# A change to a kernel

A Trainium2 kernel in raw Bass. Each change is traced through the code before it is run; then its result is given, and at the end why.

## The inputs

From the reference program:

~~~python
kernel_name = 'mk_prb_d1_jaxref_r8_40f6f4'
~~~

The reference program's inputs, by name, type and shape:

~~~text
L0_attn_x: float32 [2, 1024, 256]
L0_attn_Wq: float32 [256, 256]
L0_attn_Wk: float32 [64, 256]
L0_attn_Wv: float32 [64, 256]
L0_attn_Wo: float32 [256, 256]
L0_ffn_router_w: float32 [256, 8]
L0_ffn_shared_gate: float32 [256, 256]
L0_ffn_shared_up: float32 [256, 256]
L0_ffn_shared_down: float32 [256, 256]
L0_ffn_w_gate: float32 [8, 256, 128]
L0_ffn_w_up: float32 [8, 256, 128]
L0_ffn_w_down: float32 [8, 128, 256]
~~~

## The kernel

This version passes the check below. Parts that the changes do not touch are left out, as marked.

~~~python
from contextlib import ExitStack
import numpy as np
import concourse.bass as bass
from concourse import mybir
ALU = mybir.AluOpType
ACT = mybir.ActivationFunctionType
AX = mybir.AxisListType
F32 = mybir.dt.float32
BF16 = mybir.dt.bfloat16
P = 128
B, S, E = 2, 1024, 256
H, KV = 32, 8
D = E // H
REP = H // KV
N = B * S
KE = E // P
BLK = 512
NBLK = N // BLK
TB = BLK // P
NT = N // P
EXP = 8
FT = 2 + EXP
EPS = 1e-5
HALF = D // 2
QPART = (0, 0, 0, 1, 2, 1)
KPART = (2, 1, 0, 0, 0, 1)
NP = len(QPART)
SR = NP * D
MR = 3
SH = 64
G = B * KV
KT = S // P
QH = S // BLK
STEPS = QH * KT
UNITS = REP * (S // P) * (S // BLK)
UPS = UNITS // STEPS
LEAD = 4
AHEAD = UNITS + LEAD * UPS
ROT = 4
LSTEPS = 2 * STEPS
TURNS = (G * STEPS - ROT) // LSTEPS
PSLOTS = 4
VW = 32
# ... lines 44 to 52 stand in the diff
    with ctx:
        def sb(name, shape, dt=F32):
            return ctx.enter_context(nc.sbuf_tensor(name, shape, dt))
        def sem(name):
            return ctx.enter_context(nc.semaphore(name))
        bank = [ctx.enter_context(nc.psum_tensor(f"bank{n}", [P, 2 * BLK], F32)) for n in range(4)]
        def pb(n):
            return bank[n // 2][:, (n % 2) * BLK:(n % 2 + 1) * BLK]
        q_stacks = nc.dram_tensor("q_stacks", (NP, G * REP * D, S), BF16).ap()
        k_stacks = nc.dram_tensor("k_stacks", (NP, G * D, S), BF16).ap()
        weights_by_expert = nc.dram_tensor("weights_by_expert", (EXP, N), F32).ap()
        max_rows = nc.dram_tensor("max_rows", (2, 2, 2, MR, S), BF16).ap()
        heads_out = nc.dram_tensor("heads_out", (G, REP, D + 1, S), F32).ap()
        res = sb("res", [P, NT, E])
        xn = sb("xn", [P, NT, E])
        xnT = sb("xnT", [P, KE, N])
# ... lines 69 to 78 stand in the diff
        mix = sb("mix", [P, EXP, FBLK])
        work = sb("work", [P, FT * FBLK + GU * 3 * FBLK])
        parts = sb("parts", [P, 2, 3, BLK], BF16)
        q1 = sb("q1", [P, 2, 2, S], BF16)
        k1 = sb("k1", [P, 2, S], BF16)
        q2 = sb("q2", [P, 2, 2, S], BF16)
        k2 = sb("k2", [P, 2, S], BF16)
# ... lines 86 to 95 left out
        comb = sb("comb", [P, EXP, NT])
        combT = sb("combT", [P, P])
        unit_max = sb("unit_max", [P, 2, UNITS])
        neg_max = sb("neg_max", [P, 2, UNITS // 2])
        neg_maxT = sb("neg_maxT", [REP * KT, P])
        neg_rest = sb("neg_rest", [REP * KT, P])
# ... lines 102 to 108 stand in the diff
        rope_a = [probs[:, n, 0:BLK] for n in range(2)]
        rope_b = [probs[:, n, BLK:2 * BLK] for n in range(2)]
        x_in = [sem(f"x_in{q}") for q in range(NBLK)]
        tables_in, w_qk_in, w_gu_in, w_dn_in = sem("tables_in"), sem("w_qk_in"), sem("w_gu_in"), sem("w_dn_in")
        w_o_in, w_vr_in = sem("w_o_in"), sem("w_vr_in")
        ident_in, tables_k_in, before_in = sem("ident_in"), sem("tables_k_in"), sem("before_in")
        filled = sem("filled")
# ... lines 116 to 118 left out
        qk_ready, qk_read, rope_sum = sem("qk_ready"), sem("qk_read"), sem("rope_sum")
        part1, rest1, part2, part3 = sem("part1"), sem("rest1"), sem("part2"), sem("part3")
        stacked = [sem(f"stacked{n}") for n in range(2)]
        vr_ready, vr_read = sem("vr_ready"), sem("vr_read")
# ... lines 123 to 126 left out
        gu_ready, gu_kept, gu_read, hid_steps, down_done, res_done = (
            sem("gu_ready"), sem("gu_kept"), sem("gu_read"), sem("hid_steps"), sem("down_done"), sem("res_done"))
        qk1_in = [sem(f"qk1_in{n}") for n in range(2)]
        qk2_in = [sem(f"qk2_in{n}") for n in range(2)]
        m_ready, m_done, neg_ready = sem("m_ready"), sem("m_done"), sem("neg_ready")
        s_ready, s_done = sem("s_ready"), sem("s_done")
        rest_done, parts_ready, rows_stored = sem("rest_done"), sem("parts_ready"), sem("rows_stored")
        rows_in = [sem(f"rows_in{n}") for n in range(2)]
        v_ready, pv_done, pv_read = sem("v_ready"), sem("pv_done"), sem("pv_read")
        heads_free = [sem(f"heads_free{n}") for n in range(2)]
        attn_in = [sem(f"attn_in{c}") for c in range(5)]
        den_done, attn_done, o_ready, o_done, out_sent = (
# ... lines 139 to 166 stand in the diff
            return 0 if g == 0 else entries(STEPS * g - LEAD) + 2
        def pair_entry(n):
            return entries(n // 2) + n % 2
        def unit_of(u):
            return u // 4 % KT, u // 2 % 2, u // 32 * 2 + u % 2
# ... lines 172 to 182 stand in the diff
            for t in range(ROT):
                one(t, 0)
            with eng.Fori(0, TURNS) as i:
                for t in range(ROT, ROT + LSTEPS):
# ... lines 187 to 194 stand in the diff
                    does[what](n)
        block = ctx.enter_context(nc.Block())
        @block.sync
        def _(sp):
            xv = x.rearrange("(t p) e -> p t e", p=P)
            at = P + EXP * EXP
            def load_x(q):
                sp.dma_start(res[:, q * TB:(q + 1) * TB, :], xv[:, q * TB:(q + 1) * TB, :]).then_inc(x_in[q], 16)
            load_x(0)
            sp.dma_start(w_qk[:, :, :, :], wqkv).then_inc(w_qk_in, 16)
# ... lines 205 to 209 left out
            sp.wait_ge(x_in[3], 16)
            sp.dma_start(w_gu[:, :, :, :, :], wgu).then_inc(w_gu_in, 16)
            sp.dma_start(w_dn[:, :, :], wdn).then_inc(w_dn_in, 16)
            sp.dma_start(w_o[:, :, :], wo).then_inc(w_o_in, 16)
            def store_parts(r):
                kind, a, q = ROPE[r]
                sp.wait_ge(part3, r + 1)
                for part in range(3):
                    js = [j for j in range(NP) if (QPART if kind == "q" else KPART)[j] == part]
                    js = slice(js[0], js[-1] + 1, js[1] - js[0] if len(js) > 1 else 1)
                    for half in range(1 if kind == "q" else 2):
# ... lines 221 to 229 left out
                        sp.dma_start(to.rearrange("j f s -> f j s"), src.unsqueeze(1).to_broadcast((rows, n, BLK))
                                     ).then_inc(stacked[r % 2], 16)
            def load_mix(blk):
                sp.dma_start(mix[:, :, :], weights_by_expert[:, bass.ds(blk * FBLK, FBLK)].unsqueeze(0).to_broadcast(
                    (P, EXP, FBLK))).then_inc(mix_in, 16)
            def comb_out(_):
                sp.wait_ge(comb_kept, 1)
# ... lines 237 to 251 stand in the diff
                    sp.dma_start(max_rows[n, h // 2, h % 2].rearrange("m (t p) -> t m p", p=P),
                                 neg_parts[h * KT:(h + 1) * KT, :, :]).then_inc(rows_stored, 16)
                sp.wait_ge(rows_stored, 16 * REP * (g + 1) + 32 * REP * i)
                for h in range(2):
                    sp.dma_start(q2[SH * h + SR:SH * h + SR + MR, n, :, :],
                                 max_rows[n, :, h].rearrange("a m s -> m a s")).then_inc(rows_in[n], 16)
            def send_heads(k, g_dyn, i):
                sp.wait_ge(pv_read, k + 1 + 4 * i)
                for j in range(REP):
                    sp.dma_start(heads_out.rearrange("g r d s -> (g r) d s")[
                        bass.ds(g_dyn * REP + j, 1), :, (k % 2) * BLK:(k % 2 + 1) * BLK].rearrange("o d s -> (o d) s"),
                        heads[32 * j:32 * j + D + 1, k % 2, :]).then_inc(heads_free[k % 2], 16)
            def load_heads(c):
                g0, g1, half = PIECES[c]
                for n in range(2):
                    if half is None or half == n:
                        sp.wait_ge(heads_free[n], 16 * REP * (g1 + 1))
                for k0 in range(g0, g1, KV // KE):
                    k1_ = min(g1, k0 + KV // KE)
                    a, b, rows, at = piece_place(k0, k1_, half)
                    src = heads_out.rearrange("g r d s -> (g r) d s")[k0 * REP:k1_ * REP, :, at]
                    to = slice(b * S + at.start, b * S + at.stop)
# ... lines 274 to 296 stand in the diff
                    if g + 1 < G:
                        sp.wait_ge(s_ready, entries(g * STEPS) + (2 * LSTEPS + 2) * i)
                        load_stacks(q2, k2, gd + 1, (g + 1) % 2, qk2_in[(g + 1) % 2])
                    if g + 2 < G:
                        sp.wait_ge(m_ready, UNITS * (g + 1) + 2 * UNITS * i)
                        load_stacks(q1, k1, gd + 2, g % 2, qk1_in[g % 2])
                if s == 11:
# ... lines 304 to 326 stand in the diff
            pool.memset(k2[:, :, :], 1.0).then_inc(filled, 1)
            pool.memset(v_now[:, :, :, :], 1.0).then_inc(filled, 1)
            pool.memset(zeros[:, :], 0.0).then_inc(filled, 1)
            def rope_add(r):
                pool.wait_ge(qk_read, 2 * (r + 1))
                pool.tensor_tensor(rope_a[r % 2], rope_a[r % 2], rope_b[r % 2], ALU.add).then_inc(rope_sum, 1)
            def third_part(r):
                pool.wait_ge(part2, r + 1)
# ... lines 335 to 341 stand in the diff
                pool.tensor_tensor(th, th, gate, ALU.mult).then_inc(hid_steps, 1)
# ... lines 343 to 350 stand in the diff
                        pool.wait_ge(mix_in, 16 * (blk + 1) + 16 * i)
                    pool.wait_ge(hid_steps, done + 3 + grow)
                    pool.tensor_tensor(hid[:, m, :], hid[:, m, :], mix[:, m - 2, :], ALU.mult).then_inc(hid_steps, 1)
            def values(g, n):
                v = v_all[:, :, :, :, :].rearrange("p b k t d -> p (b k) t d")[:, bass.ds(g, 1), :, :].rearrange(
                    "p o t d -> p (o t) d")
                pool.tensor_tensor(v_now[:, n, :, 0:D], v,
                                   zeros[:, 0:KT * D].rearrange("p (t d) -> p t d", t=KT), ALU.add).then_inc(v_ready, 1)
            def split_maxima(g, i):
                ent = turn_entry(g) + 1
                pool.wait_ge(s_done, ent + (2 * LSTEPS + 2) * i)
                if g > 0:
                    pool.wait_ge(rows_stored, 16 * REP * g + 32 * REP * i)
                pool.tensor_tensor(neg_parts[:, 0, :], neg_maxT[:, :], zeros[0:REP * KT, :], ALU.add
                                   ).then_inc(rest_done, 1)
                pool.wait_ge(rest_done, 3 * g + 1 + 6 * i)
                pool.tensor_tensor(neg_parts[:, 1, :], neg_maxT[:, :], neg_parts[:, 0, :], ALU.subtract
                                   ).then_inc(rest_done, 1)
                pool.tensor_tensor(neg_rest[:, :], neg_maxT[:, :], neg_parts[:, 0, :], ALU.subtract
                                   ).then_inc(rest_done, 1)
# ... lines 371 to 384 stand in the diff
                    if g >= 1:
                        pool.wait_ge(pv_done, STEPS * g + LSTEPS * i)
# ... lines 387 to 394 stand in the diff
            at = P + EXP * EXP
            act.dma_start(ident[:, :], tables[:, 0:P]).then_inc(ident_in, 16)
            act.dma_start(cos_sin[:, :, :], tables[:, at:at + 2 * S].rearrange("p (c s) -> p c s", c=2)
                          ).then_inc(tables_in, 16)
            act.dma_start(w_vr[:, :, :], wvr).then_inc(w_vr_in, 16)
            act.dma_start(before[:, :], tables[:, P:P + EXP * EXP]).then_inc(before_in, 16)
            def root(q):
# ... lines 402 to 404 left out
            def keep_turned(q):
                act.wait_ge(turned, 2 * q + 1)
                act.activation(xnT[:, 0, q * BLK:(q + 1) * BLK], pb(4), ACT.Copy).then_inc(turned_a, 1)
            def first_part(r):
                act.wait_ge(rope_sum, r + 1)
                if r >= 2:
                    act.wait_ge(stacked[r % 2], stored(r - 2))
                act.activation(parts[:, r % 2, 0, :], rope_a[r % 2], ACT.Copy).then_inc(part1, 1)
            def second_part(r):
                act.wait_ge(rest1, r + 1)
                act.activation(parts[:, r % 2, 1, :], rope_b[r % 2], ACT.Copy).then_inc(part2, 1)
            def keep_vr(q):
                act.wait_ge(vr_ready, q + 1)
                vr = pb(6)[:, 0:TB * (KV * D + EXP)].rearrange("p (t c) -> p t c", t=TB)
                b, t0 = q // QH, (q % QH) * TB
                act.activation(v_all[:, b, :, t0:t0 + TB, :].rearrange("p k t d -> p t k d"),
                               vr[:, :, 0:KV * D].rearrange("p t (k d) -> p t k d", k=KV), ACT.Copy
                               ).then_inc(vr_read, 1)
                act.activation(logits[:, q * TB:(q + 1) * TB, :], vr[:, :, KV * D:], ACT.Copy).then_inc(vr_read, 1)
            def router_exp(_):
                act.wait_ge(top_max, 1)
                act.activation(rt[:, 1, :, :], rt[:, 0, :, :], ACT.Exp).then_inc(top_exp, 1)
            def keep_comb(_):
                act.wait_ge(comb_turned, 1)
                act.activation(combT[:, :], pb(6)[:, 0:P], ACT.Copy).then_inc(comb_kept, 1)
# ... lines 430 to 454 stand in the diff
                act.activation(heads[:, k % 2, :], pb(6), ACT.Copy).then_inc(pv_read, 1)
            def one(t, i):
                g, s = t // STEPS, t % STEPS
                for n in (2 * t, 2 * t + 1):
                    act.wait_ge(s_ready, pair_entry(n) + 1 + (2 * LSTEPS + 2) * i)
                    if n % 2 == 0 and n >= PSLOTS:
# ... lines 461 to 468 stand in the diff
                    turned_maxima(g + 1, i)
            act.wait_ge(part3, ROPES)
            steps(act, one)
            keep_heads(2 * G - 1, 0)
        @block.vector
        def _(dve):
# ... lines 475 to 479 left out
            def norm(q):
                sl = slice(q * TB, (q + 1) * TB)
                dve.wait_ge(x_in[q], 16)
                for t in range(q * TB, (q + 1) * TB):
                    last = nc.vector.bn_stats(stats[:, t, :], res[:, t, :])
                link(last)
                for t in range(q * TB, (q + 1) * TB):
                    last = nc.vector.bn_aggr(mv[:, t, :], stats[:, t, :])
                link(last)
                nc.vector.tensor_scalar(ln[:, 0, sl], mv[:, sl, 1], EPS, None, ALU.add).then_inc(var_ready, 1)
# ... lines 490 to 498 left out
            def keep_turned(q):
# ... lines 500 to 518 left out
            def router(_):
                dve.wait_ge(vr_read, 2 * NBLK)
# ... lines 521 to 534 left out
                link(nc.vector.tensor_tensor(
                    rank[:, 1], rank[:, 1],
                    before[:, :].rearrange("p (o e j) -> p o e j", o=1, e=EXP).to_broadcast((P, NT, EXP, EXP)), ALU.mult))
                link(nc.vector.tensor_tensor(rank[:, 0], rank[:, 0], rank[:, 1], ALU.add))
                link(nc.vector.tensor_reduce(rt[:, 1, :, :], rank[:, 0], AX.X, ALU.add))
# ... lines 540 to 546 stand in the diff
                g, u = m // UNITS, m % UNITS
                qt, kh, h = unit_of(u)
                if u == 0 and g >= 2:
                    dve.wait_ge(neg_ready, g - 1 + 2 * i)
                dve.wait_ge(m_ready, m + 1 + 2 * UNITS * i)
                col = (h * KT + qt) * 2 + kh
                nc.vector.tensor_reduce(unit_max[:, g % 2, col:col + 1], pb(m_bank(m)), AX.X, ALU.max
                                        ).then_inc(m_done, 1)
                if u == UNITS - 1:
                    dve.wait_ge(m_done, m + 1 + 2 * UNITS * i)
                    if g >= 1:
                        dve.wait_ge(s_ready, turn_entry(g - 1) + 1 + (2 * LSTEPS + 2) * i)
                    nc.vector.tensor_reduce(neg_max[:, g % 2, :],
                                            unit_max[:, g % 2, :].rearrange("p (c k) -> p c k", k=2), AX.X, ALU.max,
                                            negate=True).then_inc(neg_ready, 1)
# ... lines 562 to 589 stand in the diff
            def turn(q):
                pe.wait_ge(xn_ready, TB * (q + 1))
                if q >= 1:
                    pe.wait_ge(turned_a, q)
                    pe.wait_ge(turned_d, q)
                for k in range(KE):
                    for t in range(TB):
                        last = nc.tensor.transpose(pb(4 + k)[:, t * P:(t + 1) * P],
                                                   xn[:, q * TB + t, k * P:(k + 1) * P], ident[:, :])
                    last.then_inc(turned, 1)
            def project(r):
# ... lines 601 to 606 left out
                if r >= 2:
                    pe.wait_ge(qk_read, 2 * (r - 1))
                for rot in range(2):
                    to = pb(2 * (r % 2) + rot)
                    for k in range(KE):
                        if kind == "q":
                            last = nc.tensor.matmul(to, w_qk[:, k, rot, a * P:(a + 1) * P],
                                                    xnT[:, k, q * BLK:(q + 1) * BLK], start=(k == 0), stop=(k == KE - 1))
                        else:
                            for half in range(2):
                                tok = a * S + half * BLK
                                last = nc.tensor.matmul(to[half * SH:(half + 1) * SH, :],
# ... lines 619 to 621 left out
            def values_router(q):
# ... lines 623 to 626 left out
                if q >= 1:
                    pe.wait_ge(vr_read, 2 * q)
                C = KV * D + EXP
                for t in range(TB):
                    for k in range(KE):
                        last = nc.tensor.matmul(pb(6)[:, t * C:(t + 1) * C],
                                                xnT[:, k, q * BLK + t * P:q * BLK + (t + 1) * P],
                                                w_vr[:, k, :], start=(k == 0), stop=(k == KE - 1))
                last.then_inc(vr_ready, 1)
            def turn_comb(_):
                pe.wait_ge(comb_ready, 1)
                pe.wait_ge(vr_read, 2 * NBLK)
                nc.tensor.transpose(pb(6)[:, 0:P], comb[:, :, :].rearrange("p e t -> p (e t)"), ident[:, :]
                                    ).then_inc(comb_turned, 1)
            def feed_forward(blk, j, i):
# ... lines 642 to 651 stand in the diff
                                          xnT[:, k, bass.ds((blk + i) * FBLK, FBLK)], start=(k == 0), stop=(k == KE - 1))
                    if j % UP_MM == UP_MM - 1:
                        mm.then_inc(gu_ready, 1)
# ... lines 655 to 665 stand in the diff
                        mm.then_inc(down_done, 1)
            def unit(m, i):
                g, u = m // UNITS, m % UNITS
# ... lines 669 to 675 stand in the diff
                    pe.wait_ge(turned_a, NBLK)
                    pe.wait_ge(turned_d, NBLK)
                rows = slice(SH * (h % 2), SH * (h % 2) + SH)
                nc.tensor.matmul(pb(m_bank(m)), q1[rows, n, h // 2, qt * P:(qt + 1) * P],
                                 k1[rows, n, kh * BLK:(kh + 1) * BLK], start=True, stop=True).then_inc(m_ready, 1)
            def turn_maxima(g, i):
                ent = turn_entry(g)
                pe.wait_ge(neg_ready, g + 1 + 2 * i)
                if ent >= 2:
                    pe.wait_ge(s_done, ent - 1 + (2 * LSTEPS + 2) * i)
                nc.tensor.transpose(s_slot(ent)[0:REP * KT, 0:P], neg_max[:, g % 2, :], ident[:, :]).then_inc(s_ready, 1)
            def scores(n, i):
# ... lines 688 to 690 left out
                if e >= 2:
                    pe.wait_ge(s_done, e - 1 + (2 * LSTEPS + 2) * i)
                for h in range(2):
                    rows = slice(SH * h, SH * h + SH)
                    last = nc.tensor.matmul(s_slot(e)[:, h * BLK:(h + 1) * BLK], k2[rows, g % 2, kt * P:(kt + 1) * P],
                                            q2[rows, g % 2, n % 2, qh * BLK:(qh + 1) * BLK], start=True, stop=True)
                last.then_inc(s_ready, 1)
            def weigh_values(t, i):
                g, kt, k = t // STEPS, t % KT, t // KT
                if kt == 0 and k >= 1:
                    pe.wait_ge(pv_read, k + 4 * i)
                if t % STEPS == 0:
                    pe.wait_ge(v_ready, g + 1 + 2 * i)
                pe.wait_ge(s_done, pair_entry(2 * t + 1) + 1 + (2 * LSTEPS + 2) * i)
                for h in range(REP):
                    n = 2 * t + h // 2
                    last = nc.tensor.matmul(pb(6)[32 * h:32 * h + 32, :], v_now[:, g % 2, kt, :],
# ... lines 708 to 722 stand in the diff
                for n in range(2):
                    for m in range(AHEAD + UPS * t + 2 * n, AHEAD + UPS * t + 2 * n + 2):
                        if m < G * UNITS:
# ... lines 726 to 762 stand in the diff
    sg, su, eg, eu = a(L0_ffn_shared_gate), a(L0_ffn_shared_up), a(L0_ffn_w_gate), a(L0_ffn_w_up)
    gate = np.concatenate([sg, eg.transpose(1, 0, 2).reshape(E, -1)], 1).reshape(E, FT, P)
    up = np.concatenate([su, eu.transpose(1, 0, 2).reshape(E, -1)], 1).reshape(E, FT, P)
    wgu = np.stack([gate, up], 2).reshape(KE, P, FT, 2, P).transpose(1, 0, 2, 3, 4)
    wdn = np.concatenate([a(L0_ffn_shared_down).reshape(2, P, E), a(L0_ffn_w_down)]).transpose(1, 0, 2)
# ... lines 768 to 779 stand in the diff
    nc = bacc.Bacc("TRN2", target_bir_lowering=False, num_devices=1)
    aps = {k: nc.dram_tensor(k, v.shape, mybir.dt.from_np(v.dtype), kind="ExternalInput").ap()
           for k, v in arrays.items()}
# ... lines 783 to 786 left out
~~~

## The check

Each version is built for the chip and then run in the instruction-level simulator with its race detector on. The run must end, and the outputs must be finite and agree with the reference within bounds. A version can fail by a data race, a semaphore race, a deadlock, NaN or inf, wrong values, a read of memory that it has not written, or a refusal by the build. The simulator fills memory that was never written with NaN and refuses most reads of bytes that still belong to an earlier tile.

## Change 1, to the kernel above

~~~diff
--- before.py
+++ after.py
@@ -44,9 +44,10 @@
 SCALE = 1.0 / float(np.sqrt(D))
 FBLK = N // (TURNS + 1)
 FTB = FBLK // P
-SLOTS = 2 * LSTEPS
 UP_MM = 2 * KE
-DOWN_AT = SLOTS - FT * FTB
+DOWN_AT = UP_MM * FT + 2
+SLOTS = DOWN_AT + FT * FTB
+LAST = G * STEPS - ROT - TURNS * LSTEPS
 GU = 3
 def ffn_attention_block(nc, x, wqkv, wo, wgu, wdn, wvr, tables, out):
     ctx = ExitStack()
@@ -69,10 +70,8 @@
         w_gu = sb("w_gu", [P, KE, FT, 2, P])
         w_dn = sb("w_dn", [P, FT, E])
         w_o = sb("w_o", [P, KE, E])
-        w_qk = sb("w_qk", [P, KE, 2, 2 * P + SH])
         w_vr = sb("w_vr", [P, KE, KV * D + EXP])
-        cos_sin = sb("cos_sin", [P, 2, S])
-        cos_sin_k = sb("cos_sin_k", [P, 2, BLK])
+        early = sb("early", [P, 2 * S + 2 * BLK + KE * 2 * (2 * P + SH)])
         ident = sb("ident", [P, P])
         zeros = sb("zeros", [P, P])
         before = sb("before", [P, EXP * EXP])
@@ -102,7 +101,10 @@
         neg_parts = sb("neg_parts", [REP * KT, MR, P], BF16)
         hid = work[:, 0:FT * FBLK].rearrange("p (m n) -> p m n", m=FT)
         gu = work[:, FT * FBLK:].rearrange("p (o w n) -> p o w n", o=GU, w=3)
-        attnT = work[:, 0:KE * N].rearrange("p (a n) -> p a n", a=KE)
+        cos_sin = early[:, 0:2 * S].rearrange("p (c s) -> p c s", c=2)
+        cos_sin_k = early[:, 2 * S:2 * S + 2 * BLK].rearrange("p (c s) -> p c s", c=2)
+        w_qk = early[:, 2 * S + 2 * BLK:].rearrange("p (k r f) -> p k r f", k=KE, r=2)
+        attnT = early[:, 0:KE * N].rearrange("p (a n) -> p a n", a=KE)
         xflat = xn[:, :, :].rearrange("p t e -> p (t e)")
         denT = xflat.rearrange("p (a n) -> p a n", a=KE)
         rank = xflat[:, 0:2 * NT * EXP * EXP].rearrange("p (w t e j) -> p w t e j", w=2, t=NT, e=EXP)
@@ -139,28 +141,45 @@
             sem("den_done"), sem("attn_done"), sem("o_ready"), sem("o_done"), sem("out_sent"))
         ROPE = []
         for b in range(B):
-            ROPE += [("q", a, QH * b + q) for q in range(QH) for a in range(KE)] + [("k", b, None)]
+            ROPE += [("q", 0, QH * b), ("k", b, None), ("q", 0, QH * b + 1), ("q", 1, QH * b), ("q", 1, QH * b + 1)]
         ROPES = len(ROPE)
         def stored(r):
             return sum(16 * 3 * (1 if ROPE[j][0] == "q" else 2) for j in range(r % 2, r + 1, 2))
+        def ffn_place(t):
+            if ROT <= t < ROT + TURNS * LSTEPS:
+                p = (t - ROT) % LSTEPS
+                return p, range(2 * p, min(2 * p + 2, SLOTS))
+            p = t - ROT - TURNS * LSTEPS
+            if p < 0:
+                return None, ()
+            first = (SLOTS - 2 * (LAST - 2))
+            lo = 3 * min(p, first) + 2 * max(p - first, 0)
+            return p, range(min(lo, SLOTS), min(lo + (3 if p < first else 2), SLOTS))
+        def ffn_blk(t):
+            return 0 if t < ROT + TURNS * LSTEPS else TURNS
+        def tiles_up(t):
+            return [j // UP_MM for j in ffn_place(t)[1] if j < UP_MM * FT and j % UP_MM == UP_MM - 1]
+        def steps_before(t, n):
+            p = ffn_place(t)[0]
+            return t - n if p is not None and p >= n else 0
         def hid_count(m):
             return 3 * m + max(m - 2, 0)
         HID = hid_count(FT)
         AHEAD_ORDER = [
-            ("norm", 0), ("turn", 0), ("norm", 1), ("rope", 0), ("turn", 1), ("rope", 1), ("vr", 0), ("rest", 0),
-            ("norm", 2), ("rope", 2), ("rest", 1), ("rope", 3), ("turn", 2), ("rest", 2), ("vr", 1), ("rope", 4),
-            ("rest", 3), ("norm", 3), ("rest", 4), ("loads", 0), ("turn", 3), ("vr", 2), ("vr", 3), ("rope", 5),
-            ("rope", 6), ("rest", 5), ("router", 0), ("rest", 6)]
-        more = [("rope", 7), ("rope", 8), ("rest", 7), ("rope", 9), ("rest", 8), ("rest", 9), ("comb", 0)]
-        slot = 0
-        for p in range(AHEAD // 2):
-            AHEAD_ORDER += [("m", 2 * p), ("m", 2 * p + 1)]
-            if more:
-                AHEAD_ORDER.append(more.pop(0))
-            elif slot < SLOTS:
-                AHEAD_ORDER += [("f", slot), ("f", slot + 1)]
-                slot += 2
-        AHEAD_ORDER += [("f", j) for j in range(slot, SLOTS)]
+            ("norm", 0), ("turn", 0), ("norm", 1), ("turn", 1), ("project", 0), ("rope", 0), ("project", 1), ("rest", 0),
+            ("rope", 1), ("project", 2), ("rest", 1), ("norm", 2), ("rope", 2), ("rest", 2), ("project", 3), ("turn", 2),
+            ("loads", 0), ("norm", 3), ("rope", 3), ("rest", 3), ("turn", 3), ("vr", 0), ("vr", 1), ("vr", 2), ("vr", 3),
+            ("project", 4), ("project", 5), ("router", 0), ("rope", 4), ("rest", 4), ("loads", 1)]
+        more = [x for r in range(5, ROPES) for x in (
+            [("project", r + 1)] * (r + 1 < ROPES) + [("rope", r), ("m", 2), ("rest", r), ("m", 2)])] + [("comb", 0)]
+        m = 0
+        for what, n in more:
+            if what == "m":
+                AHEAD_ORDER += [("m", m), ("m", m + 1)]
+                m += 2
+            else:
+                AHEAD_ORDER.append((what, n))
+        AHEAD_ORDER += [("m", n) for n in range(m, UNITS)] + [("maxima", 0)] + [("m", n) for n in range(UNITS, AHEAD)]
         def entries(t):
             return 1 + 2 * t + min((t + LEAD - 1) // STEPS, G - 1)
         def turn_entry(g):
@@ -172,11 +191,15 @@
         def m_bank(m):
             return 4 + m % 2
         PIECES = [(0, KV, None), (KV, KV + 4, None), (KV + 4, G - 1, None), (G - 1, G, 0), (G - 1, G, 1)]
-        PIECE_STEPS = [G * STEPS - 20, G * STEPS - 19, G * STEPS - 12, G * STEPS - 4]
+        LOAD_STEPS = [G * STEPS - 26, G * STEPS - 25, G * STEPS - 12, G * STEPS - 4]
+        DIVIDE_STEPS = [G * STEPS - 19, G * STEPS - 17, G * STEPS - 7]
+        PROJECT_STEP = G * STEPS - 16
         def piece_place(g0, g1, half):
             b, k = g0 // KV, g0 % KV
             rows = slice(k % 4 * REP * D, (k % 4 + g1 - g0) * REP * D)
             return k // 4, b, rows, slice(0, S) if half is None else slice(half * BLK, (half + 1) * BLK)
+        def out_bank(t):
+            return pb(4 + t % 2 if t < NT // B else t - NT // B)
         def s_slot(e):
             return bank[e % 2]
         def steps(eng, one):
@@ -187,8 +210,6 @@
                     one(t, i)
             for t in range(ROT + TURNS * LSTEPS, G * STEPS):
                 one(t, 0)
-        def place(t):
-            return (t - ROT) % LSTEPS if ROT <= t < ROT + TURNS * LSTEPS else None
         def ahead(**does):
             for what, n in AHEAD_ORDER:
                 if what in does:
@@ -237,15 +258,13 @@
                 sp.dma_start(weights_by_expert.rearrange("e (t p) -> (e t) p", p=P), combT[:, :]
                              ).then_inc(comb_stored, 16)
                 sp.wait_ge(comb_stored, 16)
-                load_mix(0)
             def load_stacks(q_to, k_to, g, n, landed):
-                for h in range(REP):
-                    at = SH * (h % 2)
-                    sp.dma_start(q_to[at:at + SR, n, h // 2, :], q_stacks[:, bass.ds(g * REP * D + h * D, D), :]
-                                 ).then_inc(landed, 16)
                 for h in range(2):
-                    sp.dma_start(k_to[SH * h:SH * h + SR, n, :], k_stacks[:, bass.ds(g * D, D), :]
-                                 ).then_inc(landed, 16)
+                    at = SH * h
+                    sp.dma_start(q_to[at:at + SR, n, :, :].rearrange("r a s -> r (a s)"),
+                                 q_stacks[:, bass.ds(g * REP * D + h * 2 * D, 2 * D), :].rearrange(
+                                     "j (d a) s -> j d (a s)", a=2)).then_inc(landed, 16)
+                    sp.dma_start(k_to[at:at + SR, n, :], k_stacks[:, bass.ds(g * D, D), :]).then_inc(landed, 16)
             def maxima_rows(g, n, i):
                 sp.wait_ge(parts_ready, g + 1 + 2 * i)
                 for h in range(REP):
@@ -274,23 +293,31 @@
                     sp.dma_start(attnT[rows, a, to], src[:, 0:D, :]).then_inc(attn_in[c], 16)
                     sp.dma_start(denT[rows, a, to], src[:, D:D + 1, :].to_broadcast(
                         ((k1_ - k0) * REP, D, at.stop - at.start))).then_inc(attn_in[c], 16)
-            def first_loads(_):
-                for r in (3, 4):
+            def send_out(q):
+                sp.wait_ge(o_done, TB * (q + 1))
+                sp.dma_start(out.rearrange("(t p) e -> p t e", p=P)[:, q * TB:(q + 1) * TB, :],
+                             res[:, q * TB:(q + 1) * TB, :]).then_inc(out_sent, 16)
+            def first_loads(n):
+                if n == 0:
+                    for r in (1, 2):
+                        sp.wait_ge(stacked[r % 2], stored(r))
+                    sp.wait_ge(filled, 4)
+                    load_stacks(q1, k1, 0, 0, qk1_in[0])
+                else:
+                    load_stacks(q1, k1, 1, 1, qk1_in[1])
+                    load_stacks(q2, k2, 0, 0, qk2_in[0])
+            def first_maxima(_):
+                for r in (ROPES - 2, ROPES - 1):
                     sp.wait_ge(stacked[r % 2], stored(r))
-                sp.wait_ge(filled, 4)
-                load_stacks(q1, k1, 0, 0, qk1_in[0])
-                load_stacks(q1, k1, 1, 1, qk1_in[1])
-                load_stacks(q2, k2, 0, 0, qk2_in[0])
-            ahead(rest=store_parts, comb=comb_out, loads=first_loads)
-            for r in (ROPES - 2, ROPES - 1):
-                sp.wait_ge(stacked[r % 2], stored(r))
-            maxima_rows(0, 0, 0)
+                maxima_rows(0, 0, 0)
+            ahead(rest=store_parts, comb=comb_out, loads=first_loads, maxima=first_maxima)
             def one(t, i):
                 g, s = t // STEPS, t % STEPS
                 gd = g + 2 * i
-                if place(t) == 1:
-                    sp.wait_ge(hid_steps, HID + HID * i)
-                    load_mix(i + 1)
+                if ffn_place(t)[0] == 0:
+                    blk = ffn_blk(t)
+                    sp.wait_ge(hid_steps, 1 + HID * blk + HID * i)
+                    load_mix(blk + i)
                 if s == 1 and g >= 1:
                     send_heads(2 * g - 1, gd - 1, i)
                 if s == 4:
@@ -304,23 +331,24 @@
                     send_heads(2 * g, gd, i)
                 if s == 15 and g + 1 < G:
                     maxima_rows(g + 1, (g + 1) % 2, i)
-                for c, at in enumerate(PIECE_STEPS):
+                for c, at in enumerate(LOAD_STEPS):
                     if t == at:
-                        if c == 0:
-                            sp.wait_ge(res_done, TURNS + 1)
                         load_heads(c)
+                if t == G * STEPS - 2:
+                    send_out(0)
+                    send_out(1)
             steps(sp, one)
             send_heads(2 * G - 1, G - 1, 0)
             load_heads(4)
-            ov = out.rearrange("(t p) e -> p t e", p=P)
-            for q in range(NBLK):
-                sp.wait_ge(o_done, TB * (q + 1))
-                sp.dma_start(ov[:, q * TB:(q + 1) * TB, :], res[:, q * TB:(q + 1) * TB, :]).then_inc(out_sent, 16)
+            send_out(2)
+            send_out(3)
             sp.wait_ge(out_sent, 16 * NBLK)
         @block.gpsimd
         def _(pool):
             for n in range(2):
                 pool.sem_inc(heads_free[n], 16 * REP)
+            for done in (hid_steps, down_done, res_done):
+                pool.sem_inc(done, 1)
             pool.memset(q1[:, :, :, :], 0.0).then_inc(filled, 1)
             pool.memset(q2[:, :, :, :], 0.0).then_inc(filled, 1)
             pool.memset(k1[:, :, :], 1.0).then_inc(filled, 1)
@@ -335,7 +363,7 @@
                 pool.tensor_tensor(parts[:, r % 2, 2, :], rope_b[r % 2], parts[:, r % 2, 1, :], ALU.subtract
                                    ).then_inc(part3, 1)
             def hidden(blk, m, i):
-                done, grow = HID * blk + hid_count(m), HID * i
+                done, grow = 1 + HID * blk + hid_count(m), HID * i
                 o = m % GU
                 th, gate, up = gu[:, o, 0, :], gu[:, o, 1, :], gu[:, o, 2, :]
                 pool.wait_ge(gu_kept, 2 * (FT * blk + m + 1) + 2 * FT * i)
@@ -343,8 +371,8 @@
                 pool.wait_ge(hid_steps, done + 1 + grow)
                 pool.tensor_tensor(th, th, gate, ALU.add).then_inc(hid_steps, 1)
                 pool.wait_ge(hid_steps, done + 2 + grow)
-                if m == 0 and blk >= 1:
-                    pool.wait_ge(down_done, blk + i)
+                if m == 0:
+                    pool.wait_ge(down_done, 1 + blk + i)
                 pool.tensor_tensor(hid[:, m, :], th, up, ALU.mult).then_inc(hid_steps, 1)
                 if m >= 2:
                     if m == 2:
@@ -371,14 +399,12 @@
                 pool.wait_ge(rest_done, 3 * g + 3 + 6 * i)
                 pool.tensor_tensor(neg_parts[:, 2, :], neg_rest[:, :], neg_parts[:, 1, :], ALU.subtract
                                    ).then_inc(parts_ready, 1)
-            def hidden_ahead(j):
-                if j % UP_MM == UP_MM - 1 and j < UP_MM * FT:
-                    hidden(0, j // UP_MM, 0)
-            ahead(rope=rope_add, rest=third_part, f=hidden_ahead)
-            pool.wait_ge(vr_read, 2 * NBLK)
-            pool.wait_ge(filled, 6)
-            values(0, 0)
-            split_maxima(0, 0)
+            def first_split(_):
+                pool.wait_ge(vr_read, 2 * NBLK)
+                pool.wait_ge(filled, 6)
+                values(0, 0)
+                split_maxima(0, 0)
+            ahead(rope=rope_add, rest=third_part, maxima=first_split)
             def one(t, i):
                 g, s = t // STEPS, t % STEPS
                 if s == 3 and g + 1 < G:
@@ -387,8 +413,8 @@
                     values(g + 1 + 2 * i, (g + 1) % 2)
                 if s == STEPS - LEAD + 1 and g + 1 < G:
                     split_maxima(g + 1, i)
-                if place(t) is not None and place(t) % 2 and 3 <= place(t) <= 2 * FT + 1:
-                    hidden(1, (place(t) - 3) // 2, i)
+                for m in tiles_up(steps_before(t, 2)):
+                    hidden(ffn_blk(t), m, i)
             steps(pool, one)
         @block.scalar
         def _(act):
@@ -430,25 +456,18 @@
             def keep_gu(blk, m, i):
                 o = m % GU
                 act.wait_ge(gu_ready, FT * blk + m + 1 + FT * i)
-                if m >= GU:
-                    act.wait_ge(hid_steps, HID * blk + hid_count(m - GU + 1) + HID * i)
-                elif blk >= 1:
-                    act.wait_ge(hid_steps, HID * blk + HID * i)
+                act.wait_ge(hid_steps, 1 + HID * blk + (hid_count(m - GU + 1) if m >= GU else 0) + HID * i)
                 act.activation(gu[:, o, 0, :], pb(7)[:, 0:FBLK], ACT.Tanh, scale=0.5).then_inc(gu_kept, 1)
                 act.activation(gu[:, o, 1:3, :], pb(7).rearrange("p (w n) -> p w n", w=2), ACT.Copy, scale=0.5
                                ).then_inc(gu_kept, 1)
-            def gu_ahead(j):
-                if j % UP_MM == UP_MM - 1 and j < UP_MM * FT:
-                    keep_gu(0, j // UP_MM, 0)
-            ahead(norm=root, turn=keep_turned, rope=first_part, rest=second_part, vr=keep_vr, router=router_exp,
-                  comb=keep_comb, f=gu_ahead)
             def turned_maxima(g, i):
                 ent = turn_entry(g)
                 act.wait_ge(s_ready, ent + 1 + (2 * LSTEPS + 2) * i)
                 if g > 0:
                     act.wait_ge(parts_ready, g + 2 * i)
                 act.activation(neg_maxT[:, :], s_slot(ent)[0:REP * KT, 0:P], ACT.Copy).then_inc(s_done, 1)
-            turned_maxima(0, 0)
+            ahead(norm=root, turn=keep_turned, rope=first_part, rest=second_part, vr=keep_vr, router=router_exp,
+                  comb=keep_comb, maxima=lambda _: turned_maxima(0, 0))
             def keep_heads(k, i):
                 act.wait_ge(pv_done, KT * (k + 1) + LSTEPS * i)
                 act.wait_ge(heads_free[k % 2], 16 * REP * (k // 2 + 1) + 32 * REP * i)
@@ -461,8 +480,9 @@
                         act.wait_ge(pv_done, (n - PSLOTS) // 2 + 1 + LSTEPS * i)
                     act.activation(probs[:, n % PSLOTS, :], s_slot(pair_entry(n))[:, :], ACT.Exp, scale=SCALE
                                    ).then_inc(s_done, 1)
-                    if n % 2 == 0 and place(t) is not None and place(t) % 2 == 0 and 2 <= place(t) <= 2 * FT:
-                        keep_gu(1, (place(t) - 2) // 2, i)
+                    if n % 2 == 0:
+                        for m in tiles_up(steps_before(t, 1)):
+                            keep_gu(ffn_blk(t), m, i)
                     if n % 2 == 1 and t >= KT and t % KT == 0:
                         keep_heads(t // KT - 1, i)
                 if s == STEPS - LEAD and g + 1 < G:
@@ -540,7 +560,7 @@
                 nc.vector.scalar_tensor_tensor(comb[:, :, :].rearrange("p e t -> p t e"), rt[:, 1, :, :], 2.0,
                                                rt[:, 0, :, :], ALU.is_lt, ALU.mult).then_inc(comb_ready, 1)
             def add_down(i):
-                dve.wait_ge(down_done, i + 1)
+                dve.wait_ge(down_done, i + 2)
                 r = res[:, bass.ds(i * FTB, FTB), :].rearrange("p t e -> p (t e)")
                 nc.vector.scalar_tensor_tensor(r, pb(7), 2.0, r, ALU.mult, ALU.add).then_inc(res_done, 1)
             def unit(m, i):
@@ -562,28 +582,39 @@
             ahead(norm=norm, turn=keep_turned, rope=rope_products, rest=first_rest, router=router,
                   m=lambda m: unit(m, 0))
             def one(t, i):
-                if place(t) == 0:
-                    add_down(i)
-                elif t == ROT + TURNS * LSTEPS:
-                    add_down(TURNS)
                 for m in range(AHEAD + UPS * t, AHEAD + UPS * (t + 1)):
                     if m < G * UNITS:
                         unit(m, i)
-            steps(dve, one)
-            divided = 0
-            for c, (g0, g1, half) in enumerate(PIECES):
+                p = ffn_place(t)[0]
+                if p is not None and t < ROT + TURNS * LSTEPS and p == LSTEPS - 1:
+                    add_down(i)
+                if t == G * STEPS - 1:
+                    add_down(TURNS)
+                for c, at in enumerate(DIVIDE_STEPS):
+                    if t == at:
+                        divide(c)
+                if PROJECT_STEP < t <= PROJECT_STEP + NT // B:
+                    add_attention(t - PROJECT_STEP - 1)
+            def divide(c):
+                g0, g1, half = PIECES[c]
                 places = [piece_place(k0, min(g1, k0 + 4), half) for k0 in range(g0, g1, 4)]
                 dve.wait_ge(attn_in[c], 32 * len(places))
                 for a, b, rows, at in places:
                     to = slice(b * S + at.start, b * S + at.stop)
                     nc.vector.reciprocal(denT[rows, a, to], denT[rows, a, to]).then_inc(den_done, 1)
-                    divided += 1
-                    dve.wait_ge(den_done, divided)
+                    divided[0] += 1
+                    dve.wait_ge(den_done, divided[0])
                     nc.vector.tensor_tensor(attnT[rows, a, to], attnT[rows, a, to], denT[rows, a, to], ALU.mult
                                             ).then_inc(attn_done, 1)
-            for t in range(NT):
+            def add_attention(t):
                 dve.wait_ge(o_ready, t + 1)
-                nc.vector.tensor_tensor(res[:, t, :], pb(t % 8)[:, 0:E], res[:, t, :], ALU.add).then_inc(o_done, 1)
+                nc.vector.tensor_tensor(res[:, t, :], out_bank(t)[:, 0:E], res[:, t, :], ALU.add).then_inc(o_done, 1)
+            divided = [0]
+            steps(dve, one)
+            divide(3)
+            divide(4)
+            for t in range(NT // B, NT):
+                add_attention(t)
         @block.tensor
         def _(pe):
             pe.wait_ge(ident_in, 16)
@@ -642,10 +673,7 @@
                 if j < UP_MM * FT:
                     m, w, k = j // UP_MM, j % UP_MM // KE, j % KE
                     if m == 0 and j == 0:
-                        if blk == 0:
-                            pe.wait_ge(w_gu_in, 16)
-                        else:
-                            pe.wait_ge(res_done, blk + i)
+                        pe.wait_ge(res_done, 1 + blk + i)
                     elif j % UP_MM == 0:
                         pe.wait_ge(gu_kept, 2 * (FT * blk + m) + 2 * FT * i)
                     mm = nc.tensor.matmul(pb(7)[:, w * FBLK:(w + 1) * FBLK], w_gu[:, k, m, w, :],
@@ -655,11 +683,9 @@
                 elif j >= DOWN_AT:
                     tt, m = (j - DOWN_AT) // FT, (j - DOWN_AT) % FT
                     if j == DOWN_AT:
-                        if blk == 0:
-                            pe.wait_ge(w_dn_in, 16)
                         pe.wait_ge(gu_kept, 2 * FT * (blk + 1) + 2 * FT * i)
                     if tt == 0:
-                        pe.wait_ge(hid_steps, HID * blk + hid_count(m + 1) + HID * i)
+                        pe.wait_ge(hid_steps, 1 + HID * blk + hid_count(m + 1) + HID * i)
                     mm = nc.tensor.matmul(pb(7)[:, tt * E:(tt + 1) * E], hid[:, m, tt * P:(tt + 1) * P],
                                           w_dn[:, m, :], start=(m == 0), stop=(m == FT - 1))
                     if j == SLOTS - 1:
@@ -669,7 +695,7 @@
                 qt, kh, h = unit_of(u)
                 n = g % 2
                 if u == 0:
-                    pe.wait_ge(qk1_in[n], 96 * (g // 2 + 1) + 96 * i)
+                    pe.wait_ge(qk1_in[n], 64 * (g // 2 + 1) + 64 * i)
                 if m >= 2:
                     pe.wait_ge(m_done, m - 1 + 2 * UNITS * i)
                 else:
@@ -708,15 +734,23 @@
                                             probs[:, n % PSLOTS, (h % 2) * BLK:(h % 2 + 1) * BLK],
                                             start=(kt == 0), stop=(kt == KT - 1))
                 last.then_inc(pv_done, 1)
-            ahead(turn=turn, rope=project, vr=values_router, comb=turn_comb, m=lambda m: unit(m, 0),
-                  f=lambda j: feed_forward(0, j, 0))
-            pe.wait_ge(qk_read, 2 * ROPES)
+            def first_maxima(_):
+                pe.wait_ge(qk_read, 2 * ROPES)
+                turn_maxima(0, 0)
+            def project_out(t):
+                for a in range(KE):
+                    last = nc.tensor.matmul(out_bank(t)[:, 0:E], attnT[:, a, t * P:(t + 1) * P], w_o[:, a, :],
+                                            start=(a == 0), stop=(a == KE - 1))
+                last.then_inc(o_ready, 1)
+            ahead(turn=turn, project=project, vr=values_router, comb=turn_comb, m=lambda m: unit(m, 0),
+                  maxima=first_maxima)
             pe.wait_ge(comb_kept, 1)
-            turn_maxima(0, 0)
+            pe.wait_ge(w_gu_in, 16)
+            pe.wait_ge(w_dn_in, 16)
             def one(t, i):
                 g, s = t // STEPS, t % STEPS
                 if s == 0:
-                    pe.wait_ge(qk2_in[g % 2], 96 * (g // 2 + 1) + 96 * i)
+                    pe.wait_ge(qk2_in[g % 2], 64 * (g // 2 + 1) + 64 * i)
                     pe.wait_ge(rows_in[g % 2], 32 * (g // 2 + 1) + 32 * i)
                 scores(2 * t, i)
                 scores(2 * t + 1, i)
@@ -726,37 +760,41 @@
                             unit(m, i)
                     if n == 0 and t >= 1:
                         weigh_values(t - 1, i)
-                    if place(t) is not None:
-                        feed_forward(1, 2 * place(t) + n, i)
+                    for j in ffn_place(t)[1][n:1 + 2 * n]:
+                        feed_forward(ffn_blk(t), j, i)
                 if s == STEPS - LEAD and g + 1 < G:
                     turn_maxima(g + 1, i)
+                if PROJECT_STEP <= t < PROJECT_STEP + NT // B:
+                    o = t - PROJECT_STEP
+                    if o == 0:
+                        pe.wait_ge(w_o_in, 16)
+                        pe.wait_ge(attn_done, 2)
+                        pe.wait_ge(res_done, TURNS + 1)
+                        pe.wait_ge(m_done, G * UNITS)
+                    if o >= 2:
+                        pe.wait_ge(o_done, o - 1)
+                    project_out(o)
             steps(pe, one)
             weigh_values(G * STEPS - 1, 0)
-            pe.wait_ge(w_o_in, 16)
-            for t in range(NT):
-                if t == 0:
-                    pe.wait_ge(pv_read, 2 * G)
-                    pe.wait_ge(m_done, G * UNITS)
-                    pe.wait_ge(s_done, entries(G * STEPS))
-                    pe.wait_ge(res_done, TURNS + 1)
-                if t >= 8:
-                    pe.wait_ge(o_done, t - 7)
+            pe.wait_ge(pv_read, 2 * G)
+            pe.wait_ge(o_done, NT // B)
+            pe.wait_ge(s_done, entries(G * STEPS))
+            pe.wait_ge(res_done, TURNS + 2)
+            for t in range(NT // B, NT):
                 if t % TB == 0:
-                    pe.wait_ge(attn_done, (2, 2, 5, 6)[t // TB])
-                for a in range(KE):
-                    last = nc.tensor.matmul(pb(t % 8)[:, 0:E], attnT[:, a, t * P:(t + 1) * P], w_o[:, a, :],
-                                            start=(a == 0), stop=(a == KE - 1))
-                last.then_inc(o_ready, 1)
+                    pe.wait_ge(attn_done, 5 if t == NT // B else 6)
+                project_out(t)
 def kernel(L0_attn_x, L0_attn_Wq, L0_attn_Wk, L0_attn_Wv, L0_attn_Wo, L0_ffn_router_w, L0_ffn_shared_gate,
            L0_ffn_shared_up, L0_ffn_shared_down, L0_ffn_w_gate, L0_ffn_w_up, L0_ffn_w_down):
     import concourse.bacc as bacc
     from concourse.bass_utils import run_bass_kernel_spmd
     def a(v):
         return np.asarray(v)
+    order = np.arange(E).reshape(KV, 2, 2, D).transpose(0, 2, 3, 1).reshape(-1)
     swap = np.arange(E).reshape(-1, 2, HALF)[:, ::-1].reshape(-1)
     wq, wk, wv = a(L0_attn_Wq), a(L0_attn_Wk), a(L0_attn_Wv)
-    plain = np.concatenate([wq, wk])
-    other = np.concatenate([wq[swap], wk[swap[:KV * D]]])
+    plain = np.concatenate([wq[order], wk])
+    other = np.concatenate([wq[swap[order]], wk[swap[:KV * D]]])
     wqkv = np.stack([plain.T, other.T], 1).reshape(KE, P, 2, -1).transpose(1, 0, 2, 3)
     wvr = np.concatenate([wv.T, a(L0_ffn_router_w)], 1).reshape(KE, P, -1).transpose(1, 0, 2)
     wo = a(L0_attn_Wo).T.reshape(KE, P, E).transpose(1, 0, 2)
@@ -768,12 +806,12 @@
     f = np.float32
     inv = (f(1.0) / np.power(f(10000.0), np.arange(0, D, 2, dtype=f) / f(D))).astype(f)
     angle = np.outer(np.arange(S, dtype=f), inv).astype(f)
-    cos = np.cos(angle).T[np.arange(P) % HALF]
-    sin = np.sin(angle).T[np.arange(P) % HALF]
-    sign = np.where(np.arange(P) % D < HALF, f(-1), f(1))[:, None]
+    def rotation(dim):
+        sign = np.where(dim < HALF, f(-1), f(1))[:, None]
+        return np.cos(angle).T[dim % HALF], np.sin(angle).T[dim % HALF] * sign
     before = np.broadcast_to(np.tril(np.ones((EXP, EXP), f), -1).reshape(1, -1), (P, EXP * EXP))
-    stack = [np.concatenate([v[:SH, :BLK], v[:SH, BLK:]]) for v in (cos, sin * sign)]
-    tables = np.concatenate([np.eye(P, dtype=f), before, cos, sin * sign, *stack], 1).astype(f)
+    stack = [np.concatenate([v[:SH, :BLK], v[:SH, BLK:]]) for v in rotation(np.arange(P) % D)]
+    tables = np.concatenate([np.eye(P, dtype=f), before, *rotation(order[:P] % D), *stack], 1).astype(f)
     arrays = {"x": a(L0_attn_x).reshape(N, E), "wqkv": wqkv, "wo": wo, "wgu": wgu, "wdn": wdn, "wvr": wvr,
               "tables": tables}
     arrays = {k: np.ascontiguousarray(v) for k, v in arrays.items()}
~~~

### Trace

1. The diff, hunk by hunk.
 - Constants: `DOWN_AT` 42, `SLOTS` 62, `LAST` = 256-4-224 = 28.
 - `early` holds `cos_sin`, `cos_sin_k`, `w_qk`, and later `attnT`, which leaves `work`.
 - New `ROPE` order, `ffn_place`, `tiles_up`, `steps_before`, `AHEAD_ORDER`.
 - New step lists `LOAD_STEPS`, `DIVIDE_STEPS`, `PROJECT_STEP`, and `out_bank`.
 - SP: `load_mix` moved into the steps, `load_stacks` in 4 DMAs, `send_out`, `first_loads`, `first_maxima`.
 - Pool: `sem_inc` by 1 on `hid_steps`, `down_done`, `res_done`; `hidden` shifted by 1; `first_split`.
 - ACT: `keep_gu` waits and its place in the steps.
 - DVE: `add_down`, `divide`, `add_attention` inside the steps.
 - PE: `feed_forward` waits, 64 instead of 96, feed-forward slots per step, `project_out`.
 - Host: `order` permutes Q rows and the tables.

2. Values: STEPS=16, G=16, UNITS=64, AHEAD=80, ROT=4, LSTEPS=32, TURNS=7, FT=10, UP_MM=4, FBLK=256, HID=38. `early` has 2048+1024+1280 = 4352 columns, and `attnT` needs 2*2048 = 4096. It fits. The old tables and weights are last used in the rope stage, and `attnT` is loaded from t=230 on behind `heads_free`, which ACT's attention steps lead to. ACT enters those steps only after `act.wait_ge(part3, ROPES)`.

3. Do the permuted Q rows land where the old ones did? `order` maps (kv, y, d, x) to original head x*2+y. `load_stacks` takes 16 rows from `g * REP * D + h * 2 * D`, splits them `(d a)`, and puts a=x in the head-pair dim at partition 64*h. Old code put head h at `SH * (h % 2)` and `h // 2`, the same place. The rotation tables use `order[:P] % D`, and `swap[order]` rotates the same rows. Two Q and two K DMAs give 4*16 = 64, which matches `64 * (g // 2 + 1)`. This closes.

4. Does the ahead order stall? `project` for r>=2 waits `2 * (r - 1)`. `project 2` stands after `rope 1`, `project 5` after `rope 3` (needs 8), and each later `project r+1` after `rope r-1`. `first_loads(0)` waits for r=1 and r=2, which cover both slots of `stacked` and the three entries (q 0, k, q 1) that group 0 needs. `maxima` stands after unit 63, whose DVE reduction raises `neg_ready` to 1; PE then transposes, ACT copies, Pool splits, SP stores. No cycle shows. The lines left out of `project` hold its waits on the turned blocks; the order places turns 0 and 1 before `project 0`, and turns 2 and 3 before `project 5`.

5. Do the three initial increments make a wait ambiguous? PE's first slot waits `res_done` >= 1, which only Pool's `sem_inc` can meet. The first DVE increment follows `down_done` >= 2, whose PE increment follows `hid_steps` from Pool. So the initial increments come before all others. `hidden` starts from `1 + HID * blk + hid_count(m)`; tiles 0 and 1 make 3 increments each and tiles 2 to 9 make 4, total 38. It agrees.

6. The loop turns: `ffn_place` gives slots 2p and 2p+1. Tile m ends at slot 4m+3, p=2m+1, second half. The next tile starts at slot 4m+4, p=2m+2. For m=0 that is slot 3 at p=1 and slot 4 at p=2. Slot 4 waits `gu_kept` for tile 0. ACT performs `keep_gu(0)` in step p=2 after the exp of its even pair, which needs only `scores(2 * t, i)`. PE issues both scores of step p=2 before its slot 4. So ACT can proceed and the wait is met. At p=19 tile 9 ends, ACT keeps it at p=20, and slot 42 at p=21 finds it. p=31 is empty, and `add_down(i)` is there on DVE. All seven turns can run.

7. The tail: t=228..255, `first` = 62-2*26 = 10, so p<10 takes three slots: p=0 has 0,1,2; p=1 has 3,4,5; p=2 has 6,7,8. PE takes `ffn_place(t)[1][n:1 + 2 * n]`, so one slot at n=0 and two at n=1. At t=229 (p=1) PE runs slot 3 at n=0, which ends tile 0 of block 7 and raises `gu_ready` to 71. At n=1 comes slot 4, with m=1 and `j % UP_MM == 0`.

8. Can slot 4 go on at t=229? The line is `pe.wait_ge(gu_kept, 2 * (FT * blk + m) + 2 * FT * i)`, with blk=7, m=1, i=0: 142. Blocks 0 to 6 leave 140. The two missing increments are those of `keep_gu(7, 0, 0)`. ACT calls it through `tiles_up(steps_before(t, 1))`. At ACT's t=229 that looks at step 228, slots 0..2, and gives nothing. At t=230 it looks at step 229 and gives m=0.

9. Can ACT reach that call at t=230? Ahead of it stands `act.wait_ge(s_ready, pair_entry(n) + 1 + ...)` with n=460. `entries(230)` = 1+460+min(233//16, 15) = 475, so the wait is for 476. PE has issued scores up to pair 459: `entries(229)` = 1+458+14 = 473, pair 459 is entry 474, and `s_ready` stands at 475. Could a maxima transpose add the missing one? `turn_maxima` runs at s=12, and t=229 has s=5. Could scores be issued early? `scores(2 * t, i)` is called only inside PE's `one(t)`, so pair 460 comes at PE's t=230, after slot 4 in program order.

10. So PE waits at slot 4 of t=229 for ACT, and ACT waits at t=230 for PE's scores of t=230. The Trainium skill's PSUM page calls the ScalarE queue strict FIFO and keeps matmuls in program order, so neither can pass its wait. No other engine increments `gu_kept` or `s_ready`. The cycle does not depend on timing.

11. Remaining places, briefly. Later slots of the tail would meet the same pattern: p=2 holds 6,7,8, where slot 7 ends tile 1 and slot 8 starts tile 2. `out_bank` uses banks 4 and 5 for the first half, after `m_done` reaches G*UNITS, and `o_done` guards their reuse; the second half uses banks 0 to 7 behind `pv_read`, `s_done` and `res_done`. `add_down(7)` is at t=255, and PE's last down slot 61 is at p=25. These lie beyond the stall.

12. Weighing: the overlay, the counts and the Q permutation close. The certain fault is the three-slot tail: the wait for 142 on `gu_kept` and the wait for 476 on `s_ready` face each other on every schedule. No earlier fault was found. The forecast is that the kernel runs all seven turns and then deadlocks at step 229.

Verdict before the run: it deadlocks (chance of passing: 4 in 100).

### Result

The version deadlocked.

~~~text
DeadlockException: Deadlock detected!
simulate(): machine quiescent with 54 timeline(s) still parked — deadlock:
  core 0 I-1425: parked on SemWait { wait: SyncWait { sync_type: semaphore, id: 152, ant_name: Some("s_ready"), wait_mode: sem_ge_imm, wait_value: Some(476), wait_reg: None }, receive_overhead_ns: 4 }
  core 0 I-2572: parked on SemWait { wait: SyncWait { sync_type: semaphore, id: 149, ant_name: Some("m_ready"), wait_mode: sem_ge_imm, wait_value: Some(1001), wait_reg: None }, receive_overhead_ns: 7 }
  core 0 I-397: parked on SemWait { wait: SyncWait { sync_type: semaphore, id: 161, ant_name: Some("pv_read"), wait_mode: sem_ge_imm, wait_value: Some(29), wait_reg: None }, receive_overhead_ns: 0 }
[cut]
~~~

## Trying a fix

Steps 7 to 10 of the trace found this fault. The message's 476 on `s_ready` is ACT at t=230, held by slot 4 of t=229. A repair must put slots 4m+3 and 4m+4 in different steps, so the three-slot steps move behind the 40 up slots.

~~~diff
--- before.py
+++ after.py
@@ -153,7 +153,7 @@
             if p < 0:
                 return None, ()
-            first = (SLOTS - 2 * (LAST - 2))
-            lo = 3 * min(p, first) + 2 * max(p - first, 0)
-            return p, range(min(lo, SLOTS), min(lo + (3 if p < first else 2), SLOTS))
+            first = UP_MM * FT // 2
+            lo = 2 * min(p, first) + 3 * max(p - first, 0)
+            return p, range(min(lo, SLOTS), min(lo + (2 if p < first else 3), SLOTS))
         def ffn_blk(t):
             return 0 if t < ROT + TURNS * LSTEPS else TURNS
~~~

Tail steps p=0 to 19 now match the loop turns, with each tile kept one step after it ends. Slot 42 comes at p=20, beside the keep of tile 9; slot 51 comes at p=23, after Pool's tile 9 at p=21. Slot 61 moves from p=25 to p=27, the last step, where `add_down(TURNS)` waits and nothing in that step needs it. The remaining risk is a fault in the new projection or overlay that the deadlock hid. Chance of passing: 84 in 100.

The patched version passed the check.

The run confirms that the patched tail ends within the bounds; it was not run on a chip. It cures the fault: a tile's last slot and the next tile's first never share a step. It gives up the early three-slot steps and the slack after slot 61, which now stands at p=27 beside `add_down(TURNS)`. By the code, ACT could instead keep a tile at the end of the step in which it ends, so the "must" before the patch is too strong; no run tested that.

## Why change 1 failed

An engine stopped at a wait starts nothing later in its own program, so a wait must not need another engine's increment that itself needs a later instruction of the waiter. The rule comes from the code's program order and the PSUM page's FIFO statement. Before the change, two slots per step let a tile end at an odd place and the next open a step later. A chip would hang as well (not run).

The trace in hindsight. The forecast was right, by the real cause. Steps 7 to 10 decided it, and their counts hold. Step 6 is false in "needs only `scores(2 * t, i)`": an even pair with n >= PSLOTS also waits `pv_done`, t-1 plus the loop term, met by `weigh_values(t - 2, i)` in PE's previous step, so its conclusion stands. Step 4 leaned on left-out lines of `project`; the run reaching t=229 settles that the ahead order does not stall. The patched version's pass also settles steps 3 and 5 for the simulator, and the reuse of banks in step 11. The further meeting named in step 11, slots 7 and 8 at p=2, is the same fault, and the patched version lacks it: slot 8 moves to p=4.

To carry over. When a change raises the number of pipelined slots per step, or moves a slot or a wait to another step, recheck each wait inside the step against the step in which the other in-order engine performs its increment, and what that engine must first receive from later in the waiter's own program.
